# A change to a kernel

A Trainium2 kernel in raw Bass. Each change is traced through the code before it is run; then its result is given, and at the end why.

## The inputs

The reference program's inputs, by name, type and shape:

~~~text
x: float32 [4, 512, 256]
ctx_1024: float32 [4, 64, 256]
L0_xattn_Wv: float32 [256, 256]
L0_xattn_Wk: float32 [256, 256]
L0_xattn_Wq: float32 [256, 256]
L0_xattn_Wo: float32 [256, 256]
L0_xattn_bo: float32 [256]
L0_ffn_router_w: float32 [256, 8]
L0_ffn_router_b: float32 [8]
L0_ffn_w1: float32 [8, 256, 512]
L0_ffn_b1: float32 [8, 512]
L0_ffn_w2: float32 [8, 512, 256]
L0_ffn_b2: float32 [8, 256]
L0_ffn_sw1: float32 [2, 256, 512]
L0_ffn_sb1: float32 [2, 512]
L0_ffn_sw2: float32 [2, 512, 256]
L0_ffn_sb2: float32 [2, 256]
~~~

## The kernel

This version passes the check below. Parts that the changes do not touch are left out, as marked.

~~~python
import numpy as np
import concourse.bass as bass
from concourse import mybir
from contextlib import ExitStack
F32 = mybir.dt.float32
F32R = mybir.dt.float32r
BF16 = mybir.dt.bfloat16
I32 = mybir.dt.int32
U32 = mybir.dt.uint32
ALU = mybir.AluOpType
ACT = mybir.ActivationFunctionType
AX = mybir.AxisListType
P = 128
B, S, D = 4, 512, 256
TOK = B * S
NT = TOK // P
TPB = S // P
L = 64
NH, HD = 16, 16
C = D // P
NJ = NH // 2
RT = 2
HPR = 4
CT = 32
NE, NSH, HF = 8, 2, 512
HC = HF // P
EPS = 1e-5
QT_TOK = 2 * P
NPAIR = NT // 2
W1C, WPE = C * HF, C * HF + HC * D
PIECE = 512
PPE = WPE // PIECE
GRP = 512
NG = TOK // GRP
TPG = GRP // P
CHUNKS = NG * NSH * HC
CPG = NSH * HC
# ... lines 38 to 41 left out
XG_ROWS = FILL_ROW + 2 * P
NXB = 8
NW = 4
EARLY = 7
TILES = (2 * TOK + NE * (P - 1)) // P
NPR = 4
PIECES = [(e, k) for e in range(NE) for k in range(PPE)]
HALF_T, HALF_G = NT // 2, NG // 2
# ... lines 50 to 56 stand in the diff
    mean_w = lay("mean_w", [P, P])
    mask8 = lay("mask8", [P, 8])
    maskK = lay("maskK", [P, HPR])
    maskV = lay("maskV", [P, 2])
    tri = lay("tri", [P, P], BF16)
    ones = lay("ones", [P, P], BF16)
    iota8 = lay("iota8", [P, NE])
    ebase = lay("ebase", [P, NE])
# ... lines 65 to 67 left out
    rs2, nmr = lay("rs2", [P, NT]), lay("nmr", [P, NT])
# ... lines 69 to 81 left out
    return (rb_bc, rws, mean_w, mask8, maskK, maskV, tri, ones, iota8, ebase, ids, st1, mv1, ve1, rs1, st2, mv2, ve2, nm2, rs2, nmr, mx, sm, inv,
# ... lines 83 to 93 left out
def program(nc, ios, keep, scratch):
    (x, xT, ctxT_in, ctx2_in, WqT_in, WkT_in, WvT_in, WoT_in, bo, rw, rb, sb1, sb2, sw, w, b1, b2) = ios
    ident, b1T, b1_in, xg, xg_in, w_hi, w_lo, wraw, xres, row_tab, exp_tab, turn_tab, tabs_ready, acc_stored, over = keep
    xg_d, out = scratch
    with ExitStack() as es:
        def sb(name, shape, dt=F32):
            return es.enter_context(nc.sbuf_tensor(name, shape, dt))
        def sem(name):
            return es.enter_context(nc.semaphore(name))
        (WkT, WvT, ctxT, ctx2, Wq, WqT, xTs, sb2_bc, Kbd, Vbd, QT, Pr, PT, OT, WoT, bo_bc, rows, x2T, routing) = over
        sb("xres_rest", [P, NT * D - NXB * ROW])
        with ExitStack() as later:
            s_free = later.enter_context(nc.sbuf_tensor("s_free", [P, NSH, WPE], F32))
        s_hi = sb("s_hi", [P, NSH, WPE], F32R)
        with ExitStack() as brief:
            sraw = brief.enter_context(nc.sbuf_tensor("sraw", [P, NSH, WPE], F32))
        s_lo = sb("s_lo", [P, NSH, WPE], F32R)
# ... lines 111 to 113 left out
        h_hi = sb("h_hi", [P, 2, GRP], F32R)
        h_lo = sb("h_lo", [P, 2, GRP], F32R)
        sb1T = sb("sb1T", [P, NSH, HC])
        sbh = sb("sbh", [P, D])
        (rb_bc, rws, mean_w, mask8, maskK, maskV, tri, ones, iota8, ebase, ids, st1, mv1, ve1, rs1, st2, mv2, ve2, nm2, rs2, nmr, mx, sm, inv, gates,
# ... lines 119 to 125 left out
        psS = es.enter_context(nc.psum_tensor("psS", [P, 2, RT, 512], F32))
        psP = es.enter_context(nc.psum_tensor("psP", [P, 2, 512], F32))
        psA = es.enter_context(nc.psum_tensor("psA", [P, 512], F32))
        psD = es.enter_context(nc.psum_tensor("psD", [P, 512], F32))
        h_bank = [psS[:, 0, i] for i in range(2)]
        y_bank = [psS[:, 1, i, 0:D] for i in range(2)] + [psP[:, i, 0:D] for i in range(2)]
        xt_bank = [psA, psD]
        gate_bank = [psS[:, 1, 0], psD[:, :]]
        gate_rows = [psS[:, 1, 1], psA[:, :]]
        hT_bank = [psS[:, 1, i] for i in range(2)]
        res_bank = [psP[:, i, 0:D] for i in range(2)]
        x_hi = xt_hi[:, 0].rearrange("p c n -> p (c n)")[:, 0:NX * D].rearrange("p (x c n) -> p x c n", x=NX, c=C)
        x_lo = xt_lo[:, 0].rearrange("p c n -> p (c n)")[:, 0:NX * D].rearrange("p (x c n) -> p x c n", x=NX, c=C)
        hpre = sraw[:, 0, 0:2 * HF].rearrange("p (i n) -> p i n", i=2)
        hb = sraw[:, 0, 2 * HF:4 * HF].rearrange("p (i c n) -> p i c n", i=2, c=HC)
        b2_bc = s_free[:, 0].rearrange("p (e d) -> p e d", e=NE)
        wb2 = s_free[:, 1, 0:NB * D].rearrange("p (i d) -> p i d", i=NB)
        y = xres[:].rearrange("p t d -> p (t d)")[:, NXB * ROW:NXB * ROW + NYB * D].rearrange("p (i d) -> p i d", i=NYB)
        ld_wk, ld_wq, ld_wv, ld_wo, ld_ctx, ld_ctx2 = sem("ld_wk"), sem("ld_wq"), sem("ld_wv"), sem("ld_wo"), sem("ld_ctx"), sem("ld_ctx2")
        ld_x, ld_xT, ld_xT0 = [sem(f"ld_x{b}") for b in range(B)], [sem(f"ld_xT{b}") for b in range(B)], sem("ld_xT0b")
        ld_bo, ld_small, ld_s = sem("ld_bo"), sem("ld_small"), [sem(f"ld_s{s}") for s in range(NSH)]
# ... lines 147 to 153 left out
        pt_psum, pt_sb, ot_psum, ot_sb, att_psum = sem("pt_psum"), sem("pt_sb"), sem("ot_psum"), sem("ot_sb"), sem("att_psum")
        xbo_done, x1_done, x1s_done, sbh_done = sem("xbo_done"), sem("x1_done"), sem("x1s_done"), sem("sbh_done")
        st2_done, mv2_done, ve2_done, pow2_done, rs2_done = sem("st2_done"), sem("mv2_done"), sem("ve2_done"), sem("pow2_done"), sem("rs2_done")
        rows_done, x2t_psum, x2t_sb = sem("rows_done"), sem("x2t_psum"), sem("x2t_sb")
        s_hi_done, s_lo_done = sem("s_hi_done"), sem("s_lo_done")
        xhi_done, xlo_done, h_psum, g_done, hhi_done, hlo_done = sem("xhi_done"), sem("xlo_done"), sem("h_psum"), sem("g_done"), sem("hhi_done"), sem("hlo_done")
        y_psum, acc_done = sem("y_psum"), sem("acc_done")
        gt_psum, gt_sb, gates_psum, gates_read = sem("gt_psum"), sem("gt_sb"), sem("gates_psum"), sem("gates_read")
        route, gap_done, lean_done, ohs_ready, ranks_psum, slots_ready = sem("route"), sem("gap_done"), sem("lean_done"), sem("ohs_ready"), sem("ranks_psum"), sem("slots_ready")
        weights_done, scattered = sem("weights_done"), [[sem(f"scattered{h}_{k}") for k in range(2)] for h in range(2)]
        w_in = [[sem(f"w_in{e}_{i}") for i in range(2)] for e in range(NE)]
        hi_done, lo_done = [sem(f"hi_done{e}") for e in range(NE)], sem("lo_done")
        fill_ready, fill_out = sem("fill_ready"), sem("fill_out")
        y_out = [sem(f"y_out{i}") for i in range(NW)]
        b2_in, in_turn = sem("b2_in"), sem("in_turn")
        xt_psum, x3hi_done, x3lo_done = sem("xt_psum"), sem("x3hi_done"), sem("x3lo_done")
# ... lines 170 to 180 stand in the diff
            first = sum(k for m, k in table.items() if m < n)
            return range(first, first + table.get(n, 0))
        def row(t):
            return rows[t // HALF_T][:, t % HALF_T]
        def x2T_of(t, n=1):
            first = t % HALF_T * P
            return x2T[t // HALF_T][:, :, first:first + n * P]
        @block.sync
        def _(sp):
# ... lines 190 to 196 left out
            for b in range(1, B):
                sp.dma_start(xres[:, b * TPB:(b + 1) * TPB], x[:, b * TPB:(b + 1) * TPB]).then_inc(ld_x[b], 16)
# ... lines 199 to 204 left out
            for s in range(NSH):
# ... lines 206 to 208 left out
            def store(q):
                sp.wait_ge(acc_done, TPG * (q + 1))
                sp.dma_start(out[q * GRP:(q + 1) * GRP, :].rearrange("(t p) d -> p t d", p=P), xres[:, TPG * q:TPG * (q + 1)]).then_inc(acc_stored, 16)
# ... lines 212 to 225 left out
            for e in range(NE):
                r = sp.value_load(fill_i[0:1, e:e + 1], min_val=0, max_val=FILL_ROW - P)
                sp.dma_start(xg_d[bass.ds(r, P), :], filler[:]).then_inc(fill_out, 16)
# ... lines 229 to 236 left out
            def tile_in(t):
# ... lines 238 to 240 left out
                sp.dma_start(xg[:, t % NXB], xg_d[bass.ds(r, P), :]).then_inc(xg_in[t % NXB], 16)
# ... lines 242 to 251 left out
            sp.wait_ge(y_psum, CHUNKS - HC)
# ... lines 253 to 258 left out
        @block.gpsimd
        def _(pool):
# ... lines 261 to 278 left out
            pool.memset(ident[:], 0.0).then_inc(consts, 1)
            pool.wait_ge(consts, 1)
            pool.affine_select(out=ident[:], in_=ident[:], compare_op=ALU.not_equal, fill=1.0, base=0,
                               pattern=[[-1, P]], channel_multiplier=1).then_inc(consts, 1)
            def rstd1(b):
                pool.wait_ge(mv1_done, TPB * (b + 1))
                pool.tensor_tensor(out=ve1[:, b * TPB:(b + 1) * TPB], in0=mv1[:, b * TPB:(b + 1) * TPB, 1], in1=eps[:].to_broadcast([P, TPB]),
                                   op=ALU.add).then_inc(ve1_done, 1)
                pool.wait_ge(ve1_done, b + 1)
                pool.tensor_tensor(out=rs1[:, b * TPB:(b + 1) * TPB], in0=ve1[:, b * TPB:(b + 1) * TPB],
                                   in1=half[:].to_broadcast([P, TPB]), op=ALU.pow).then_inc(rs1_done, 1)
            def add_bias(t):
                pool.wait_ge(st1_done, t + 1)
                pool.tensor_tensor(out=xres[:, t], in0=xres[:, t], in1=bo_bc[:], op=ALU.add).then_inc(xbo_done, 1)
            def constants():
# ... lines 294 to 306 left out
                pool.iota(unused_f[:], pattern=[[0, (TILES + 1) // 2], [P, 2]], base=FILL_ROW, channel_multiplier=0,
                          allow_small_or_imprecise_dtypes=True).then_inc(consts, 1)
                pool.iota(ids[:], pattern=[[P, NT]], base=0, channel_multiplier=1).then_inc(consts, 1)
                pool.wait_ge(consts, 14)
                pool.affine_select(out=tri[:], in_=tri[:], compare_op=ALU.is_ge, fill=-1.0, base=-1,
                                   pattern=[[1, P]], channel_multiplier=-1).then_inc(consts, 1)
                pool.iota(idle[:, :, 0].bitcast(I32), pattern=[[P, 2]], base=TOK + P, channel_multiplier=1).then_inc(consts, 1)
# ... lines 314 to 319 stand in the diff
                if k < 2:
                    unused = xg_d[FILL_ROW + k * P:FILL_ROW + (k + 1) * P, :]
                    pool.dma_start(unused[:, 0:D], filler[:, 0:D]).then_inc(fillers, 16)
                    pool.dma_start(unused[:, D:ROW], idle[:, k]).then_inc(fillers, 16)
                else:
                    pool.dma_start(out[TOK + (k - 2) * P:TOK + (k - 1) * P, :], filler[:, 0:D]).then_inc(fillers, 16)
# ... lines 326 to 332 stand in the diff
                pool.tensor_tensor(out=s_lo[:, s, c], in0=sraw[:, s, c], in1=s_hi[:, s, c].bitcast(F32), op=ALU.subtract).then_inc(s_lo_done, 1)
            def residual(t):
                pool.wait_ge(rows_done, t + 1)
                if t == 0:
                    pool.wait_ge(sbh_done, 2)
                pool.tensor_tensor(out=xres[:, t], in0=xres[:, t], in1=sbh[:], op=ALU.add).then_inc(x1s_done, 1)
            def weigh(h, sign):
                pool.tensor_scalar(out=rows[h][:, :, D + 1], in0=lean[:, h * HALF_T:(h + 1) * HALF_T], scalar1=sign, scalar2=0.5,
                                   op0=ALU.mult, op1=ALU.add).then_inc(weights_done, 1)
# ... lines 342 to 350 stand in the diff
                    pool.tensor_tensor(out=ve2[:, t:t + 2], in0=mv2[:, t:t + 2, 1], in1=eps[:].to_broadcast([P, 2]), op=ALU.add).then_inc(ve2_done, 1)
                    pool.tensor_tensor(out=nm2[:, t:t + 2], in0=mv2[:, t:t + 2, 0], in1=minus[:].to_broadcast([P, 2]), op=ALU.mult).then_inc(ve2_done, 1)
                    pool.wait_ge(ve2_done, t + 2)
# ... lines 354 to 377 stand in the diff
                    pool.wait_ge(slots_ready, 1)
                    pool.wait_ge(weights_done, 1)
                if s >= NT + 4:
                    for t in range(3 * (s - NT - 4), min(3 * (s - NT - 3), HALF_T)):
                        scatter(0, t)
            pool.wait_ge(scattered[0][0], 16 * HALF_T)
            weigh(0, -0.5)
# ... lines 385 to 403 left out
            for t in range(TILES):
                turns = [pool.value_load(turn_tab[0:1, k * TILES + t:k * TILES + t + 1], min_val=16, max_val=16 * (TILES // NW + 2))
                         for k in range(min(max(t - NW, 0), 2))]
                for k, turn in enumerate(turns):
# ... lines 408 to 415 left out
                pool.indirect_dma_start(out, bass.IndirectOffsetOnAxis(ap=xg[:, t % NXB, D:D + 1].bitcast(U32), axis=0),
# ... lines 417 to 419 left out
        @block.scalar
        def _(act):
            A = nc.scalar
            A.dma_start(ctxT[:], ctxT_in).then_inc(ld_ctx, 16)
            A.dma_start(xres[:, 0:TPB], x[:, 0:TPB]).then_inc(ld_x[0], 16)
            A.dma_start(ctx2[:], ctx2_in).then_inc(ld_ctx2, 16)
            act.wait_ge(masks, 6)
            A.activation(warm[:], half[:], ACT.Exp)
            def queries(p):
# ... lines 429 to 431 left out
                A.activation(QT[:, p % 2], psD[:, :].rearrange("p (f n) -> p f n", f=C), ACT.Copy).then_inc(qt_sb, 1)
# ... lines 433 to 436 left out
            for h in range(HPR):
                A.activation(Kbd[:, :, 1:B, h], kt[:, :, 1:B], ACT.Copy, scale=maskK[:, h:h + 1]).then_inc(k_done, 1)
            queries(1)
            for i, bank in enumerate((psA[:, :], psP[:, 1])):
                act.wait_ge(v_psum, i + 1)
                for j in range(2):
                    v = bank.rearrange("p (b h d) -> p (b h) d", b=2, d=2 * HD)[:, :, j * HD:(j + 1) * HD]
                    o = Vbd[:, 2 * i:2 * i + 2].rearrange("p b (h d) -> p (b h) d", d=2 * HD)[:, :, j * HD:(j + 1) * HD]
                    A.activation(o, v, ACT.Copy, scale=maskV[:, j:j + 1]).then_inc(v_done, 1)
            def shared_high(k):
                s, c = k // PPE, slice(k % PPE * PIECE, (k % PPE + 1) * PIECE)
                if k % PPE == 0:
                    act.wait_ge(ld_s[s], 16)
                A.activation(s_hi[:, s, c], sraw[:, s, c], ACT.Copy).then_inc(s_hi_done, 1)
            def x_high(q):
                act.wait_ge(x2t_sb, TPG * (q + 1))
                if q >= 2:
                    act.wait_ge(h_psum, CPG * (q - 1))
                A.activation(xt_hi[:, q % 2], x2T_of(TPG * q, TPG), ACT.Copy).then_inc(xhi_done, 1)
            def high(i):
# ... lines 457 to 461 left out
                A.activation(w_cols(w_hi[:, e], k), w_cols(wraw[e], k), ACT.Copy).then_inc(hi_done[e], 1)
            def tile_high(t):
                act.wait_ge(xt_psum, t + 1)
                if t >= NX:
                    act.wait_ge(hid_psum, t - NX + 1)
                else:
                    act.wait_ge(h_psum, CHUNKS - CPG)
                A.activation(x_hi[:, t % NX], xt_bank[t % 2][:, 0:D].rearrange("p (c n) -> p c n", c=C), ACT.Copy).then_inc(x3hi_done, 1)
# ... lines 470 to 479 stand in the diff
                    if t >= 2:
                        act.wait_ge(att_psum, t - 1)
                    A.activation(OT[:, t % 2], psA[:, D:2 * D].rearrange("p (c n) -> p c n", c=C), ACT.Copy).then_inc(ot_sb, 1)
                if s < NT:
                    if s % TPB == 0:
# ... lines 485 to 502 stand in the diff
                    A.activation(warm[:], half[:], ACT.Gelu)
                    act.wait_ge(ld_small, 16 * 4)
                n = s - FIRST_CHUNK
                if n >= 0:
                    act.wait_ge(h_psum, n + 1)
# ... lines 508 to 517 stand in the diff
                        A.activation(gT[:, HALF_G * h:HALF_G * (h + 1)].rearrange("p q n -> p (q n)"), gate_bank[h][:, 0:HALF_G * P],
                                     ACT.Copy).then_inc(gt_sb, 1)
                    if n in SPLIT_X:
                        x_high(SPLIT_X[n])
                    if n in (3, 10):
                        h = n // 10
                        act.wait_ge(gap_done, h + 1)
                        A.activation(lean[:, h * HALF_T:(h + 1) * HALF_T], gap[:, h * HALF_T:(h + 1) * HALF_T], ACT.Tanh, scale=-0.5).then_inc(lean_done, 1)
                    for i in pieces(HIGHS, n):
                        high(i)
                    if n >= CHUNKS - 2:
                        tile_high(n - CHUNKS + 2)
            act.wait_ge(tabs_ready, 3)
            for t in range(TILES + 1):
                if t + 2 < TILES:
                    tile_high(t + 2)
                if t < TILES:
                    act.wait_ge(hid_psum, t + 1)
                    if t >= 2:
                        act.wait_ge(ht_psum, t - 1)
                    else:
                        act.wait_ge(y_psum, CHUNKS - HC)
                    A.activation(hpre[:, t % 2], h_bank[t % 2], ACT.Copy).then_inc(hpre_done, 1)
                if t >= 1:
                    n = t - 1
                    act.wait_ge(hb_done, n + 1)
                    if n >= 2:
# ... lines 545 to 556 stand in the diff
                        act.wait_ge(b2_in, 16)
                        act.wait_ge(h_psum, CHUNKS)
                    if n >= NB:
                        act.wait_ge(y_done, n - NB + 1)
                    A.activation(wb2[:, n % NB], b2_bc[:, bass.ds(e, 1), :].squeeze(1), ACT.Copy,
                                 scale=xg[:, n % NXB, D + 1:D + 2]).then_inc(wb2_done, 1)
        @block.vector
        def _(dve):
            V = nc.vector
            def stats(t):
                if t % TPB == 0:
                    dve.wait_ge(ld_x[t // TPB], 16)
                V.bn_stats(st1[:, t], xres[:, t]).then_inc(st1_done, 1)
            def aggregate(t):
                dve.wait_ge(st1_done, t + 1)
                V.bn_aggr(mv1[:, t], st1[:, t]).then_inc(mv1_done, 1)
            dve.wait_ge(mean_psum, 1)
            V.tensor_tensor(out=WqT[:], in0=Wq[:], in1=psA[:, 0:D].unsqueeze(1).to_broadcast([P, C, D]), op=ALU.subtract).then_inc(wq_done, 1)
# ... lines 575 to 578 left out
            for t in range(TPB):
                stats(t)
            for t in range(TPB):
                aggregate(t)
# ... lines 583 to 587 left out
            def x_low(q):
                dve.wait_ge(xhi_done, q + 1)
                if q >= 2:
                    dve.wait_ge(h_psum, CPG * (q - 1))
                V.tensor_tensor(out=xt_lo[:, q % 2], in0=x2T_of(TPG * q, TPG), in1=xt_hi[:, q % 2].bitcast(F32),
                                op=ALU.subtract).then_inc(xlo_done, 1)
            def output(q):
                dve.wait_ge(x1s_done, TPG * (q + 1))
                dve.wait_ge(y_psum, CPG * (q + 1))
                for u in range(TPG):
                    V.scalar_tensor_tensor(out=xres[:, TPG * q + u], in0=y_bank[u], scalar=1.0 / NSH, in1=xres[:, TPG * q + u],
                                           op0=ALU.mult, op1=ALU.add).then_inc(acc_done, 1)
            def low(i):
                e, k = PIECES[i]
                dve.wait_ge(hi_done[e], k + 1)
                V.tensor_tensor(out=w_cols(w_lo[:, e], k), in0=w_cols(wraw[e], k), in1=w_cols(w_hi[:, e], k).bitcast(F32),
# ... lines 604 to 671 left out
            def tile_low(t):
# ... lines 673 to 675 left out
                else:
                    dve.wait_ge(h_psum, CHUNKS - CPG)
                V.tensor_tensor(out=x_lo[:, t % NX], in0=xt_bank[t % 2][:, 0:D].rearrange("p (c n) -> p c n", c=C),
                                in1=x_hi[:, t % NX].bitcast(F32), op=ALU.subtract).then_inc(x3lo_done, 1)
            for s in range(FIRST_CHUNK + CHUNKS):
                if s < NT:
                    dve.wait_ge(scores_done, s + 1)
                    v = heads(psS[:, s % 2])
                    V.reduce_max(mx[:, s % 2], v, axis=AX.X).then_inc(max_done, 1)
                if 5 <= s < NT + 5:
# ... lines 686 to 701 stand in the diff
                    dve.wait_ge(xbo_done, t + 1)
                    V.tensor_tensor(out=xres[:, t], in0=psD[:, 0:D], in1=xres[:, t], op=ALU.add).then_inc(x1_done, 1)
                if 1 <= s <= NT:
                    dve.wait_ge(exp_done, s)
                    V.reduce_sum(sm[:, (s - 1) % 2], Pr[:, (s - 1) % NPR], axis=AX.X).then_inc(sum_done, 1)
                if 4 <= s < NT + 4:
                    t = s - 4
                    dve.wait_ge(x1_done, t + 1)
                    V.bn_stats(st2[:, t], xres[:, t]).then_inc(st2_done, 1)
# ... lines 711 to 718 left out
                if CPG < n < CHUNKS and n % CPG == 1:
                    output(n // CPG - 1)
                if 0 <= n < CHUNKS:
                    dve.wait_ge(g_done, n + 1)
                    if n >= 2:
                        dve.wait_ge(y_psum, n - 1)
                    dve.wait_ge(hhi_done, n + 1)
                    V.tensor_tensor(out=h_lo[:, n % 2], in0=g[:, n % 2], in1=h_hi[:, n % 2].bitcast(F32), op=ALU.subtract).then_inc(hlo_done, 1)
# ... lines 727 to 741 left out
                for i in pieces(LOWS, n):
                    low(i)
                if CHUNKS - 2 <= n < CHUNKS:
                    tile_low(n - CHUNKS + 2)
            dve.wait_ge(b1_in, 16)
            dve.wait_ge(tabs_ready, 3)
            for t in range(TILES + 2):
                if 1 <= t <= TILES:
                    n = t - 1
# ... lines 751 to 757 stand in the diff
                    tile_low(t + 2)
                if t == 0:
                    output(NG - 1)
                if 2 <= t:
                    n = t - 2
                    dve.wait_ge(res_psum, n + 1)
                    dve.wait_ge(wb2_done, n + 1)
# ... lines 765 to 768 left out
                    V.scalar_tensor_tensor(out=y[:, n % NYB], in0=res_bank[n % 2], scalar=xg[:, n % NXB, D + 1:D + 2],
                                           in1=wb2[:, n % NB], op0=ALU.mult, op1=ALU.add).then_inc(y_done, 1)
                if 1 <= t <= TILES:
                    n = t - 1
                    dve.wait_ge(g3_done, n + 1)
                    dve.wait_ge(h3hi_done, n + 1)
                    if n < 2:
                        dve.wait_ge(y_psum, CHUNKS - 1 + n)
                    V.tensor_tensor(out=h_lo[:, n % 2], in0=g[:, n % 2], in1=h_hi[:, n % 2].bitcast(F32), op=ALU.subtract).then_inc(h3lo_done, 1)
        @block.tensor
        def _(pe):
            T = nc.tensor
            pe.wait_ge(masks, 1)
            pe.wait_ge(ld_wq, 16)
            for c in range(C):
                last = T.matmul(psA[:, 0:D], mean_w[:], Wq[:, c], start=(c == 0), stop=(c == C - 1))
            last.then_inc(mean_psum, 1)
            pe.wait_ge(ld_wk, 16)
            pe.wait_ge(ld_ctx, 16)
            for f in range(C):
                for c in range(C):
                    last = T.matmul(psP[:, 0, f * D:(f + 1) * D], WkT[:, c, f * P:(f + 1) * P], ctxT[:, c], start=(c == 0), stop=(c == C - 1))
            last.then_inc(k_psum, 1)
            def queries(p):
                if p == 1:
                    pe.wait_ge(ld_xT0, 16)
                elif p % 2 == 0:
                    pe.wait_ge(ld_xT[2 * p // TPB], 16)
                pe.wait_ge(qt_sb, p)
                for f in range(C):
                    for c in range(C):
                        last = T.matmul(psD[:, f * D:(f + 1) * D], WqT[:, c, f * P:(f + 1) * P], xTs[:, c, p * QT_TOK:(p + 1) * QT_TOK],
                                        start=(c == 0), stop=(c == C - 1))
                last.then_inc(qt_psum, 1)
            def scores(t):
                b = t // TPB
# ... lines 805 to 811 left out
                for c in range(C):
                    for r in range(RT):
                        own = slice(r * L, (r + 1) * L)
                        last = T.matmul(psS[:, t % 2, r, c * HPR * L:(c + 1) * HPR * L], QT[own, t // 2 % 2, c, t % 2 * P:(t % 2 + 1) * P],
                                        Kbd[own, c, b].rearrange("p h k -> p (h k)"), start=True, stop=True)
                last.then_inc(scores_done, 1)
# ... lines 818 to 822 left out
            for i, bank in enumerate((psA[:, :], psP[:, 1])):
                for b in range(2 * i, 2 * i + 2):
                    for c in range(C):
                        last = T.matmul(bank[:, b % 2 * D:(b % 2 + 1) * D], ctx2[:, c, b].rearrange("p a k -> p (a k)"), WvT[:, c],
                                        start=(c == 0), stop=(c == C - 1))
                last.then_inc(v_psum, 1)
            queries(1)
            def gate_cols(h):
                pe.wait_ge(x2t_sb, (h + 1) * HALF_T)
                for i in range(HALF_G):
                    for c in range(C):
                        for j in range(TPG):
                            t = TPG * (HALF_G * h + i) + j
                            last = T.matmul(gate_bank[h][CT * j:CT * (j + 1), i * P:(i + 1) * P], rws[:, c], x2T_of(t)[:, c],
                                            start=(c == 0), stop=(c == C - 1))
                last.then_inc(gt_psum, 1)
            def gate_rows_out(h):
                pe.wait_ge(gt_sb, h + 1)
                for i in range(HALF_G):
                    last = T.transpose(gate_rows[h][:, i * P:(i + 1) * P], gT[:, HALF_G * h + i], ident[:])
                last.then_inc(gates_psum, 1)
# ... lines 844 to 850 stand in the diff
                    pe.wait_ge(pt_sb, NT)
# ... lines 852 to 860 stand in the diff
                if t == 0:
                    pe.wait_ge(gates_read, 2)
                elif t == 1:
                    pe.wait_ge(slots_ready, 2)
                else:
                    pe.wait_ge(x3lo_done, t - 1)
                for c in range(C):
                    last = T.transpose(xt_bank[t % 2][:, c * P:(c + 1) * P], xg[:, t % NXB, c * P:(c + 1) * P], ident[:])
                last.then_inc(xt_psum, 1)
# ... lines 870 to 881 stand in the diff
                    if t == 0:
                        pe.wait_ge(ld_wo, 16)
                    pe.wait_ge(ot_sb, t + 1)
                    pe.wait_ge(qt_sb, min(s // 2 + 2, NPAIR))
                    if t >= 1:
                        pe.wait_ge(x1_done, t)
                    for c in range(C):
                        last = T.matmul(psD[:, 0:D], OT[:, t % 2, c], WoT[:, c], start=(c == 0), stop=(c == C - 1))
                    last.then_inc(att_psum, 1)
                if 3 <= s < NT + 3:
                    t = s - 3
# ... lines 893 to 900 stand in the diff
                            last = T.matmul(psA[own, D + c * P:D + (c + 1) * P], Vbd[:, t // TPB, c * P + CT * j:c * P + CT * (j + 1)],
                                            PT[:, t % 2, 4 * (j // 2) + 2 * c + j % 2], start=True, stop=True)
                    last.then_inc(ot_psum, 1)
                if 2 <= s < NT + 2:
                    t = s - 2
                    pe.wait_ge(probs_done, t + 1)
                    if t == 0:
# ... lines 908 to 912 left out
                    for j in range(NJ):
                        last = T.transpose(psP[:, j // 4, j % 4 * P:(j % 4 + 1) * P], Pr[:, t % NPR, 2 * j:2 * j + 2].rearrange("p h k -> p (h k)"), ident[:])
                    last.then_inc(pt_psum, 1)
# ... lines 916 to 922 left out
                if 0 <= n - 2 < CHUNKS - 2:
                    shared_out(n - 2)
                if 0 <= n < CHUNKS:
                    q, e, k = n // CPG, n % CPG // HC, n % HC
                    if n == 0:
                        pe.wait_ge(shift_done, NT - 1)
                        pe.wait_ge(s_lo_done, NSH * PPE)
# ... lines 930 to 936 stand in the diff
                        for a, b in ((s_lo, xt_hi), (s_hi, xt_lo), (s_hi, xt_hi)):
                            last = T.matmul(h_bank[n % 2], a[:, e, wc], b[:, q % 2, c], start=(i == 0), stop=(i == 3 * C - 1))
                            i += 1
                    last.then_inc(h_psum, 1)
                if n == 0:
                    pe.wait_ge(ld_small, 16 * 4)
                    pe.wait_ge(shift_done, NT)
# ... lines 944 to 950 left out
                if n in (3, 10):
# ... lines 952 to 957 left out
                    for t in range((h + 1) * HALF_T):
                        first = max(t, h * HALF_T)
                        T.matmul(psD[:, first * NE:end * NE].rearrange("p (t e) -> p t e", e=NE), ones[:],
                                 ohs[:, t].unsqueeze(1).to_broadcast([P, end - first, NE]), start=(t == 0), stop=False)
                    T.matmul(psD[:, h * HALF_T * NE:(h + 1) * HALF_T * NE], tri[:], ohs[:, h * HALF_T:(h + 1) * HALF_T].rearrange("p t e -> p (t e)"),
                             start=False, stop=True).then_inc(ranks_psum, 1)
                if CHUNKS - 3 <= n < CHUNKS - 1:
                    x_transpose(n - CHUNKS + 3)
            pe.wait_ge(tabs_ready, 3)
            for t in range(TILES + 2):
                if t < 2:
                    shared_out(CHUNKS - 2 + t)
                if t + 2 < TILES:
                    x_transpose(t + 2)
                if t < TILES:
                    e = pe.value_load(exp_tab[0:1, t:t + 1], min_val=0, max_val=NE - 1)
                    pe.wait_ge(x3lo_done, t + 1)
                    if t == 0:
                        pe.wait_ge(lo_done, NE * PPE)
                        for k in range(NE):
                            pe.wait_ge(hi_done[k], PPE)
# ... lines 979 to 985 stand in the diff
                            last = T.matmul(h_bank[t % 2], a[:, t % NX, c], b[:, bass.ds(e, 1), c * HF:(c + 1) * HF].squeeze(1),
                                            start=(k == 0), stop=(k == 3 * C - 1))
                            k += 1
                    last.then_inc(hid_psum, 1)
                if 1 <= t <= TILES:
                    n = t - 1
                    pe.wait_ge(hpre_done, n + 1)
                    if n >= 2:
                        pe.wait_ge(hb_done, n - 1)
                    else:
                        pe.wait_ge(acc_done, NT - TPG + n + 1)
                    for c in range(HC):
                        last = T.transpose(hT_bank[n % 2][:, c * P:(c + 1) * P], hpre[:, n % 2, c * P:(c + 1) * P], ident[:])
                    last.then_inc(ht_psum, 1)
# ... lines 1000 to 1017 stand in the diff
    with ExitStack() as es:
        def sb(name, shape, dt=F32):
            return es.enter_context(nc.sbuf_tensor(name, shape, dt))
        ident = sb("ident", [P, P])
        b1T = sb("b1T", [P, NE, HC])
        row_tab = sb("row_tab", [1, TILES], I32)
        exp_tab = sb("exp_tab", [1, TILES], I32)
        turn_tab = sb("turn_tab", [1, 2 * TILES], I32)
        tabs_ready = es.enter_context(nc.semaphore("tabs_ready"))
        b1_in = es.enter_context(nc.semaphore("routed_b1_in"))
        acc_stored = es.enter_context(nc.semaphore("acc_stored"))
        xg_in = [es.enter_context(nc.semaphore(f"xg_in{i}")) for i in range(NXB)]
        with ExitStack() as first:
            def lay(name, shape, dt=F32):
                return first.enter_context(nc.sbuf_tensor(name, shape, dt))
# ... lines 1033 to 1043 left out
            WkT, WvT, ctxT = lay("WkT", [P, C, D]), lay("WvT", [P, C, D]), lay("ctxT", [P, C, B * L])
            ctx2, Wq, WqT = lay("ctx2", [P, C, B, 2, L]), lay("Wq", [P, C, D]), lay("WqT", [P, C, D])
            fit(2 * WPE, WkT, WvT, ctxT, ctx2, Wq, WqT)
            Kbd, Vbd, QT = lay("Kbd", [P, C, B, HPR, L]), lay("Vbd", [P, B, D]), lay("QT", [P, 2, C, QT_TOK])
            OT, WoT, bo_bc, sb2_bc = lay("OT", [P, 2, C, P]), lay("WoT", [P, C, D]), lay("bo_bc", [P, D]), lay("sb2_bc", [P, NSH, D])
# ... lines 1049 to 1054 left out
        w_hi = sb("w_hi", [P, NE, WPE], F32R)
        sb("end_of_rows_a", [P, HALF_T * ROW - WPE])
        with ExitStack() as second:
            wraw = [second.enter_context(nc.sbuf_tensor(f"wraw{e}", [P, WPE], F32)) for e in range(NE)]
        w_lo = sb("w_lo", [P, NE, WPE], F32R)
        sb("end_of_rows_b", [P, HALF_T * ROW - WPE])
        with ExitStack() as early:
            xres = early.enter_context(nc.sbuf_tensor("xres", [P, NT, D], F32))
        xg = sb("xg", [P, NXB, ROW])
        program(nc, [a[n] for n in ("x", "xT", "ctxT", "ctx2", "Wq", "Wk", "Wv", "Wo", "bo", "rw", "rb", "sb1", "sb2", "sw", "w", "b1", "b2")],
              (ident, b1T, b1_in, xg, xg_in, w_hi, w_lo, wraw, xres, row_tab, exp_tab, turn_tab, tabs_ready, acc_stored, over), (xg_d, out))
def rows_first(a):
    return a.reshape(C, P, -1).transpose(1, 0, 2)
def expert_weights(w1, w2):
    n = w1.shape[0]
    return np.concatenate([w1.reshape(n, C, P, HF).transpose(0, 2, 1, 3).reshape(n, P, C * HF),
                           w2.reshape(n, HC, P, D).transpose(0, 2, 1, 3).reshape(n, P, HC * D)], axis=2)
def kernel(**inputs):
# ... lines 1073 to 1077 left out
    ctxT = rows_first(v["ctx_1024"].reshape(B * L, D).T)
    laid = {
        "x": v["x"].reshape(NT, P, D).transpose(1, 0, 2),
        "xT": rows_first(v["x"].reshape(TOK, D).T),
        "ctxT": ctxT,
        "ctx2": np.stack([ctxT.reshape(P, C, B, L)] * 2, axis=3),
        "Wq": rows_first(v[X + "Wq"].T), "Wk": rows_first(v[X + "Wk"].T), "Wv": rows_first(v[X + "Wv"].T), "Wo": rows_first(v[X + "Wo"].T),
# ... lines 1085 to 1087 left out
        "sb1": v[F + "sb1"].reshape(NSH, HC, P).transpose(2, 0, 1),
# ... lines 1089 to 1091 left out
        "b1": v[F + "b1"].reshape(NE, HC, P).transpose(2, 0, 1),
# ... lines 1093 to 1102 left out
    return r.results[0]["out"][:TOK].reshape(B, S, D)
~~~

## The check

Each version is built for the chip and then run in the instruction-level simulator with its race detector on. The run must end, and the outputs must be finite and agree with the reference within bounds. A version can fail by a data race, a semaphore race, a deadlock, NaN or inf, wrong values, a read of memory that it has not written, or a refusal by the build. The simulator fills memory that was never written with NaN and refuses most reads of bytes that still belong to an earlier tile. The race detector takes semaphore waits and drains, with what follows from them, as order. Queue order serves between TensorE's matmuls and transposes, except in the row-tile case below; on another engine it does not order a compute instruction's write after an earlier compute instruction's read, whatever the distance. It also counts as data races, when nothing orders them, two engines on one PSUM bank and 32-partition quadrant, reads included; two matmuls from different row tiles of one tiling mode into one bank and quadrant; and two Pool instructions in which different Q7 cores both read or both write the same 16 partitions, the cores being counted from each operand's start partition. A wait on an engine's compute instruction covers its earlier compute instructions. Most reads of SBUF or PSUM bytes last written under another tensor's name are refused, padding included.

## Change 1, to the kernel above

~~~diff
--- before.py
+++ after.py
@@ -50,7 +50,7 @@
 NYB, NX, NB = 6, 3, 3
 SPLIT_X = {5: 1, 10: 2, 18: 3}
 HIGHS = {2: 2, 3: 2, 4: 2, 6: 2, 7: 1, 8: 2, 9: 2, 11: 2, 12: 2, 13: 2, 14: 1, 19: 2, 20: 2, 23: 2, 24: 2, 27: 2, 28: 2}
-LOWS = {5: 1, 6: 2, 7: 2, 10: 1, 14: 1, 15: 2, 16: 2, 17: 1, 18: 1, 19: 2, 20: 2, 21: 2, 22: 2, 23: 2, 24: 2, 25: 1, 26: 2, 28: 2, 29: 2}
+LOWS = {5: 1, 6: 2, 7: 2, 9: 1, 10: 1, 14: 2, 15: 2, 16: 1, 17: 1, 18: 1, 19: 2, 20: 2, 21: 2, 22: 2, 23: 2, 24: 1, 25: 1, 26: 2, 28: 2, 29: 2}
 def routing_constants(lay):
     rb_bc = lay("rb_bc", [P, NE])
     rws = lay("rws", [P, C, CT])
@@ -170,11 +170,15 @@
         hid_psum, hpre_done, ht_psum, hb_done = sem("hid_psum"), sem("hpre_done"), sem("ht_psum"), sem("hb_done")
         g3_done, h3hi_done, h3lo_done, res_psum, y_done = sem("g3_done"), sem("h3hi_done"), sem("h3lo_done"), sem("res_psum"), sem("y_done")
         wb2_done = sem("wb2_done")
-        block = es.enter_context(nc.Block())
+        block = es.enter_context(nc.Block(no_gpsimd_drain=True))
         def heads(t):
             return t.rearrange("p r (h k) -> p (r h) k", k=L)
         def w_cols(t, k):
             return t[:, k * PIECE:(k + 1) * PIECE]
+        def rows_at(s):
+            return range(s - 7, NT) if s == NT + 5 else range(max(s - 7, 0), s - 6) if s < NT + 5 else ()
+        def x2T_at(s):
+            return range(s - 8, NT) if s == NT + 6 else range(max(s - 8, 0), s - 7) if s < NT + 6 else ()
         def four(t):
             return t.rearrange("p (c n) -> p c n", c=HC)
         def pieces(table, n):
@@ -314,6 +318,7 @@
                 pool.iota(filler[:, D:D + 1].bitcast(I32), pattern=[[0, 1]], base=TOK, channel_multiplier=1).then_inc(consts, 1)
                 for i in range(2):
                     pool.tensor_copy(rows[i][:, :, D].bitcast(I32), ids[:, i * HALF_T:(i + 1) * HALF_T]).then_inc(consts, 1)
+            bias_at = [0, 4, 7, 9, 11, 13, 15, NT]
             def fill_unused(k):
                 if k == 0:
                     pool.wait_ge(consts, 19)
@@ -326,7 +331,8 @@
             constants()
             rstd1(0)
             pool.wait_ge(ld_bo, 16)
-            add_bias(0)
+            for t in range(bias_at[0], bias_at[1]):
+                add_bias(t)
             def shared_low(k):
                 pool.wait_ge(s_hi_done, k + 1)
                 s, c = k // PPE, slice(k % PPE * PIECE, (k % PPE + 1) * PIECE)
@@ -342,9 +348,9 @@
             def scatter(k, t):
                 pool.indirect_dma_start(xg_d, bass.IndirectOffsetOnAxis(ap=slots[:, k, t:t + 1], axis=0),
                                         row(t), None).then_inc(scattered[t // HALF_T][k], 16)
-            for s in range(NT + 9):
-                if s % TPB == 0 and 0 < s < NT:
-                    rstd1(s // TPB)
+            for s in range(NT + 10):
+                if s in (1, 3, 5):
+                    rstd1(s // 2 + 1)
                 if s % 2 == 0 and 5 <= s - 1 < NT + 5:
                     t = s - 6
                     pool.wait_ge(mv2_done, t + 2)
@@ -354,24 +360,25 @@
                     pool.tensor_tensor(out=rs2[:, t:t + 2], in0=ve2[:, t:t + 2], in1=half[:].to_broadcast([P, 2]), op=ALU.pow).then_inc(pow2_done, 1)
                     pool.wait_ge(pow2_done, t // 2 + 1)
                     pool.tensor_tensor(out=nmr[:, t:t + 2], in0=nm2[:, t:t + 2], in1=rs2[:, t:t + 2], op=ALU.mult).then_inc(rs2_done, 1)
-                if s + 1 < NT:
-                    add_bias(s + 1)
-                if s == 6:
+                if 1 <= s < len(bias_at) - 1:
+                    for t in range(bias_at[s], bias_at[s + 1]):
+                        add_bias(t)
+                if s == 8:
                     pool.wait_ge(ld_small, 16 * 4)
                     pool.tensor_tensor(out=sbh[:], in0=sb2_bc[:, 0], in1=sb2_bc[:, 1], op=ALU.add).then_inc(sbh_done, 1)
                     pool.wait_ge(sbh_done, 1)
                     pool.tensor_scalar(out=sbh[:], in0=sbh[:], scalar1=1.0 / NSH, scalar2=None, op0=ALU.mult).then_inc(sbh_done, 1)
-                if 8 <= s < 13:
-                    fill_unused(s - 8)
-                if 3 <= s < 3 + NSH * PPE:
-                    shared_low(s - 3)
+                if 12 <= s < 17:
+                    fill_unused(s - 12)
+                if 5 <= s < 5 + NSH * PPE:
+                    shared_low(s - 5)
                 if 1 <= s <= NT:
                     t = s - 1
                     pool.wait_ge(inv_done, t + 1)
                     pool.tensor_tensor(out=Pr[:, t % NPR], in0=Pr[:, t % NPR], in1=inv[:, t % 2].unsqueeze(2).to_broadcast([P, NH, L]),
                                        op=ALU.mult).then_inc(probs_done, 1)
-                if s >= 9:
-                    residual(s - 9)
+                if s >= 10:
+                    residual(s - 10)
                 if s == NT + 4:
                     pool.wait_ge(lean_done, 1)
                     weigh(0, 0.5)
@@ -470,10 +477,10 @@
             for s in range(FIRST_CHUNK + CHUNKS):
                 if s % 2 == 0 and 2 <= s // 2 + 1 < NPAIR:
                     queries(s // 2 + 1)
-                if 7 <= s < NT + 7:
-                    t = s - 7
-                    act.wait_ge(x2t_psum, t + 1)
-                    A.activation(x2T_of(t), psA[:, 0:D].rearrange("p (c n) -> p c n", c=C), ACT.Copy).then_inc(x2t_sb, 1)
+                for t in x2T_at(s):
+                    act.wait_ge(x2t_psum, x2T_at(s)[-1] + 1)
+                    A.activation(x2T_of(t), psA[:, (t - x2T_at(s)[0]) * D:(t - x2T_at(s)[0] + 1) * D].rearrange("p (c n) -> p c n", c=C),
+                                 ACT.Copy).then_inc(x2t_sb, 1)
                 if 3 <= s < NT + 3:
                     t = s - 3
                     act.wait_ge(ot_psum, t + 1)
@@ -485,18 +492,17 @@
                         act.wait_ge(rs1_done, s // TPB + 1)
                     act.wait_ge(shift_done, s + 1)
                     A.activation(Pr[:, s % NPR], Pr[:, s % NPR], ACT.Exp, scale=rs1[:, s:s + 1]).then_inc(exp_done, 1)
+                for t in rows_at(s):
+                    act.wait_ge(rs2_done, t // 2 + 1)
+                    A.activation(row(t)[:, 0:D], xres[:, t], ACT.Identity, scale=rs2[:, t:t + 1], bias=nmr[:, t:t + 1]).then_inc(rows_done, 1)
                 if 2 <= s < NT + 2:
                     t = s - 2
                     act.wait_ge(pt_psum, t + 1)
                     if t >= 2:
                         act.wait_ge(ot_psum, t - 1)
                     A.activation(PT[:, t % 2].rearrange("p (a j) n -> p a (j n)", a=2), psP[:], ACT.Copy).then_inc(pt_sb, 1)
-                if 6 <= s < NT + 6:
-                    t = s - 6
-                    act.wait_ge(rs2_done, t // 2 + 1)
-                    A.activation(row(t)[:, 0:D], xres[:, t], ACT.Identity, scale=rs2[:, t:t + 1], bias=nmr[:, t:t + 1]).then_inc(rows_done, 1)
-                if 2 <= s < 2 + NSH * PPE:
-                    shared_high(s - 2)
+                if 3 <= s < 3 + NSH * PPE:
+                    shared_high(s - 3)
                 if s == NT - 2:
                     x_high(0)
                 if s == NT:
@@ -508,10 +514,10 @@
                     if n >= 2:
                         act.wait_ge(hlo_done, n - 1)
                     bias = sb1T[:, n % CPG // HC, n % HC:n % HC + 1]
-                    A.activation(g[:, n % 2], h_bank[n % 2], ACT.Gelu, bias=bias).then_inc(g_done, 1)
                     if n >= 2:
                         act.wait_ge(y_psum, n - 1)
                     A.activation(h_hi[:, n % 2], h_bank[n % 2], ACT.Gelu, bias=bias).then_inc(hhi_done, 1)
+                    A.activation(g[:, n % 2], h_bank[n % 2], ACT.Gelu, bias=bias).then_inc(g_done, 1)
                     if n in (0, 7):
                         h = n // 7
                         act.wait_ge(gt_psum, h + 1)
@@ -545,12 +551,12 @@
                         act.wait_ge(h3lo_done, n - 1)
                     else:
                         act.wait_ge(hlo_done, CHUNKS - 1 + n)
-                    A.activation(four(g[:, n % 2]), hb[:, n % 2], ACT.Gelu).then_inc(g3_done, 1)
                     if n >= 2:
                         act.wait_ge(res_psum, n - 1)
                     else:
                         act.wait_ge(y_psum, CHUNKS - 1 + n)
                     A.activation(four(h_hi[:, n % 2]), hb[:, n % 2], ACT.Gelu).then_inc(h3hi_done, 1)
+                    A.activation(four(g[:, n % 2]), hb[:, n % 2], ACT.Gelu).then_inc(g3_done, 1)
                     e = act.value_load(exp_tab[0:1, n:n + 1], min_val=0, max_val=NE - 1)
                     act.wait_ge(xg_in[n % NXB], 16 * (n // NXB + 1))
                     if n == 0:
@@ -686,16 +692,17 @@
                     t = s - 5
                     dve.wait_ge(st2_done, t + 1)
                     V.bn_aggr(mv2[:, t], st2[:, t]).then_inc(mv2_done, 1)
-                if s + TPB < NT:
-                    stats(s + TPB)
                 if s < NT:
                     if s >= NPR:
                         dve.wait_ge(pt_psum, s - NPR + 1)
                     dve.wait_ge(max_done, s + 1)
                     V.tensor_tensor(out=Pr[:, s % NPR], in0=v, in1=mx[:, s % 2].unsqueeze(2).to_broadcast([P, NH, L]),
                                     op=ALU.subtract).then_inc(shift_done, 1)
-                if s + TPB < NT:
-                    aggregate(s + TPB)
+                if s < B - 1:
+                    for t in range(TPB * (s + 1), TPB * (s + 2)):
+                        stats(t)
+                    for t in range(TPB * (s + 1), TPB * (s + 2)):
+                        aggregate(t)
                 if 4 <= s < NT + 4:
                     t = s - 4
                     dve.wait_ge(att_psum, t + 1)
@@ -751,7 +758,7 @@
                     e = dve.value_load(exp_tab[0:1, n:n + 1], min_val=0, max_val=NE - 1)
                     dve.wait_ge(ht_psum, n + 1)
                     if n >= 2:
-                        dve.wait_ge(h3hi_done, n - 1)
+                        dve.wait_ge(g3_done, n - 1)
                     V.tensor_tensor(out=hb[:, n % 2], in0=four(hT_bank[n % 2]),
                                     in1=b1T[:, bass.ds(e, 1), :].squeeze(1).unsqueeze(2).to_broadcast([P, HC, P]), op=ALU.add).then_inc(hb_done, 1)
                 if t + 2 < TILES:
@@ -844,7 +851,7 @@
             def shared_out(m):
                 q, e, k = m // CPG, m % CPG // HC, m % HC
                 wc = slice(W1C + k * D, W1C + (k + 1) * D)
-                pe.wait_ge(hlo_done, m + 1)
+                pe.wait_ge(hhi_done, m + 1)
                 if m == 0:
                     pe.wait_ge(gt_sb, 1)
                     pe.wait_ge(gates_read, 1)
@@ -852,9 +859,11 @@
                 for u in range(TPG):
                     if m % CPG == 0 and q >= 1:
                         pe.wait_ge(acc_done, TPG * (q - 1) + u + 1)
-                    for i, (a, b) in enumerate(((h_hi, s_lo), (h_lo, s_hi), (h_hi, s_hi))):
-                        last = T.matmul(y_bank[u], a[:, m % 2, u * P:(u + 1) * P], b[:, e, wc],
-                                        start=(m % CPG == 0 and i == 0), stop=(m % CPG == CPG - 1 and i == 2))
+                    for i, b in enumerate((s_lo, s_hi)):
+                        T.matmul(y_bank[u], h_hi[:, m % 2, u * P:(u + 1) * P], b[:, e, wc], start=(m % CPG == 0 and i == 0), stop=False)
+                pe.wait_ge(hlo_done, m + 1)
+                for u in range(TPG):
+                    last = T.matmul(y_bank[u], h_lo[:, m % 2, u * P:(u + 1) * P], s_hi[:, e, wc], start=False, stop=(m % CPG == CPG - 1))
                 last.then_inc(y_psum, 1)
             def x_transpose(t):
                 pe.wait_ge(xg_in[t % NXB], 16 * (t // NXB + 1))
@@ -870,12 +879,12 @@
             for s in range(FIRST_CHUNK + CHUNKS):
                 if s + 1 < NT:
                     scores(s + 1)
-                if 7 <= s < NT + 7:
-                    t = s - 7
+                for t in x2T_at(s):
                     pe.wait_ge(rows_done, t + 1)
                     pe.wait_ge(ot_sb, min(s - 3, NT))
+                    first = (t - x2T_at(s)[0]) * D
                     for c in range(C):
-                        last = T.transpose(psA[:, c * P:(c + 1) * P], row(t)[:, c * P:(c + 1) * P], ident[:])
+                        last = T.transpose(psA[:, first + c * P:first + (c + 1) * P], row(t)[:, c * P:(c + 1) * P], ident[:])
                     last.then_inc(x2t_psum, 1)
                 if 4 <= s < NT + 4:
                     t = s - 4
@@ -893,8 +902,8 @@
                     pe.wait_ge(pt_sb, t + 1)
                     if t == 0:
                         pe.wait_ge(v_done, 4)
-                    if t >= 4:
-                        pe.wait_ge(x2t_sb, t - 3)
+                    if t >= 5:
+                        pe.wait_ge(x2t_sb, t - 4)
                     for c in range(C):
                         for j in range(TPB):
                             own = slice(CT * j, CT * (j + 1))
@@ -930,7 +939,7 @@
                     if n % CPG == 0:
                         pe.wait_ge(xlo_done, q + 1)
                     if n >= 2:
-                        pe.wait_ge(hhi_done, n - 1)
+                        pe.wait_ge(g_done, n - 1)
                     i = 0
                     for c in range(C):
                         wc = slice(c * HF + k * P, c * HF + (k + 1) * P)
@@ -979,7 +988,7 @@
                     if t >= 2:
                         pe.wait_ge(hpre_done, t - 1)
                     else:
-                        pe.wait_ge(hhi_done, CHUNKS - 1 + t)
+                        pe.wait_ge(g_done, CHUNKS - 1 + t)
                     k = 0
                     for c in range(C):
                         for a, b in ((x_hi, w_lo), (x_lo, w_hi), (x_hi, w_hi)):
@@ -1000,18 +1009,21 @@
                 if 2 <= t:
                     n = t - 2
                     e = pe.value_load(exp_tab[0:1, n:n + 1], min_val=0, max_val=NE - 1)
-                    pe.wait_ge(h3lo_done, n + 1)
+                    pe.wait_ge(h3hi_done, n + 1)
                     if n >= 2:
                         pe.wait_ge(y_done, n - 1)
                     else:
                         pe.wait_ge(acc_done, NT - 2 + n + 1)
-                    k = 0
                     for c in range(HC):
-                        for a, b in ((h_hi, w_lo), (h_lo, w_hi), (h_hi, w_hi)):
-                            last = T.matmul(res_bank[n % 2], a[:, n % 2, c * P:(c + 1) * P],
-                                            b[:, bass.ds(e, 1), C * HF + c * D:C * HF + (c + 1) * D].squeeze(1),
-                                            start=(k == 0), stop=(k == 3 * HC - 1))
-                            k += 1
+                        for b in (w_lo, w_hi):
+                            T.matmul(res_bank[n % 2], h_hi[:, n % 2, c * P:(c + 1) * P],
+                                     b[:, bass.ds(e, 1), C * HF + c * D:C * HF + (c + 1) * D].squeeze(1),
+                                     start=(c == 0 and b is w_lo), stop=False)
+                    pe.wait_ge(h3lo_done, n + 1)
+                    for c in range(HC):
+                        last = T.matmul(res_bank[n % 2], h_lo[:, n % 2, c * P:(c + 1) * P],
+                                        w_hi[:, bass.ds(e, 1), C * HF + c * D:C * HF + (c + 1) * D].squeeze(1),
+                                        start=False, stop=(c == HC - 1))
                     last.then_inc(res_psum, 1)
 def build(nc, a, out):
     xg_d = nc.dram_tensor("xg_d", [XG_ROWS, ROW], F32, kind="Internal").ap()
~~~

### Trace

**Step 1. The diff in order.**
- LOWS: four DVE `low` pieces move (n=9, 14, 16, 24).
- Block: `no_gpsimd_drain=True`. New helpers `rows_at`, `x2T_at`.
- Pool: `bias_at` batches `add_bias`. `rstd1` moves to s=1,3,5, sbh to s=8, `fill_unused` to 12..16, `shared_low` to 5..12, and `residual` to s-10 with 26 trips.
- ACT: x2T reads and row writes come one step later, with a pair at the end. Rows now precede PT, and `shared_high` runs at 3..10. `h_hi` is written before `g`, in both phases.
- DVE: stats and aggregates are batched at s=0,1,2. hb reuse waits on `g3_done`.
- PE: `shared_out` and the routed second matmul are split into h_hi and h_lo parts. x2T pairs into psA. h_bank reuse waits on `g_done`.

**Step 2. LOWS.** The new cumulative counts are 1,3,5,6,7 (n=5,6,7,9,10), then 9,11,12,13,14 (n=14..18), 16,18,20,22,24 (19..23), 25,26,28 (24,25,26), 30,32 (28,29). The total of 32 equals `len(PIECES)`. The highs reach 8 by n=6, 15 by n=9, 20 by n=14, 28 by n=24 and 32 by n=28. Each low therefore finds its high at or before its own n. `low` keeps `dve.wait_ge(hi_done[e], k + 1)`, so no early read arises.

**Step 3. Helper ranges.** With NT=16, `rows_at(6)` is range(0,0), empty. `rows_at(7)` gives 0, `rows_at(20)` gives 13, and `rows_at(21)` gives 14,15. `x2T_at(8)` gives 0, `x2T_at(21)` gives 13, `x2T_at(22)` gives 14,15, and later steps give `()`. Every tile appears once, and `[-1]` is evaluated only on nonempty ranges.

**Step 4. psA, a shared bank.** Can PE overwrite x2T data that ACT still reads? PE writes tile t after `rows_done, t + 1`. ACT writes row t in iteration t+7, and in that iteration the x2T read of t-1 comes first; the wait covers it. At s=20, `ot_sb` is capped at 16 and would not cover the read of tile 11 in iteration 19, but `rows_done` 13 does.

At s=22 the transposes fill columns 0:256 and 256:512. Columns D:2D held OT; `ot_sb` 16 says all were read. ACT waits for `x2t_psum` 16 before reading either, so no engine reads the bank during tile 15's transpose. `rows_done` 15 and 16 again cover the read of tile 13.

**Step 5. OT writes into the same bank.** At PE step s, t=s-3. For s=8, t=5 waits `x2t_sb` 1, the read of tile 0 just transposed. For s=18, t=15 waits 11, the read of tile 10. At s=7, t=4 needs no such wait, since no x2T was written. The preceding OT read is covered by the attention's `ot_sb, t + 1`. No collision remains here.

**Step 6. Does the later row schedule close a cycle?** Take s=8. PE wants `rows_done` 1 from ACT iteration 7. That wants `rs2_done` 1 from Pool iteration 6, which wants `mv2_done` 2 from DVE iteration 6, whose tile 1 comes through x1 in DVE 5 and attention in PE 5.

Along this chain, PE s waits on ACT s-1, which waits on Pool s-1 at latest, then DVE s-1, then PE s-1. On ACT, rows before PT delays `pt_sb`. PE needs that only in its next iteration, and `rs2` does not need it. At the end, ACT 21 needs rs2 pair 14 from Pool 20, placed before the `lean_done` wait. The chain always goes backwards.

**Step 7. Batched statistics.** DVE s=0 handles 4..7, s=1 handles 8..11, s=2 handles 12..15. `bias_at` gives 0..3 before the loop, then 4-6, 7-8, 9-10, 11-12, 13-14, 15. Pool s=2 needs `st1_done` 9 (DVE 1), and Pool s=4 needs 13 (DVE 2). `rstd1(1)`, `(2)`, `(3)` need mv1 8, 12, 16 from DVE 0, 1, 2. ACT wants them at s=4, 8, 12.

Does DVE in steps 0..2 wait on a later Pool item? The printed waits are on scores, exp, the x loads (`ld_x`) and DVE's own counts; some inverse lines are left out. In-place bias keeps `st1_done, t + 1`, and DVE's x1 keeps `xbo_done`.

Removing aggregates from steps 3..11 also removes own-engine waits. Steps 12..15 of the old code had none either, while running the same softmax instructions, and mx to shift keeps `max_done, s + 1`.

**Step 8. Other Pool shifts.** `shared_low(0)` at s=5 uses `shared_high(0)` from ACT 3; the last, 7, is at s=12 from ACT 10, making `s_lo_done` 8. sbh at s=8 precedes `residual(0)` at s=10. Residuals cover 0..15 at s=10..25. Scatters start at s=20 with tiles 0..2 and end at 22 with 6,7, while `residual(10)` has already waited for `rows_done` 11. For s=23..25 the scatter range is empty.

**Step 9. h_hi before g.** ACT has `hlo_done, n - 1` before both writes, so DVE's reads of old g and h_hi are over; `y_psum, n - 1` covers PE's reads before h_hi. h_bank's last reader is now g, and PE waits `g_done, n - 1`, then `g_done` 31 and 32 for routed t=0,1. DVE waits for both g and h_hi.

In the routed phase, hb's last reader is g, matched by `g3_done, n - 1`. Old h_hi is released by `res_psum, n - 1` and `h3lo_done, n - 1`. Each changed release has moved to the last reader.

**Step 10. Split matmuls.** `shared_out` uses four distinct banks. For m%8=0 the first s_lo matmul has start=True, and s_hi and h_lo accumulate. By the PSUM page, a start clears only its bank and written quadrants, so interleaving four banks loses nothing. h_lo is read after `hlo_done, m + 1`, and the final matmul carries `y_psum`. Per-bank `acc_done` precedes the first write of a new group.

Routed: start occurs only at c=0 with w_lo, 8 hi matmuls then 4 lo, all in `res_bank[n % 2]`. The products match the old twelve. DVE's h_lo reuse at trip t has `res_psum, t - 1` beforehand; that result needs h3lo from trip t-1, not the current one.

**Step 11. Gates and overlays.** gate_cols(0) needs x2t_sb 8, from ACT 15. gate_cols(1) needs 16, from ACT 22, where the x2T reads open the iteration. FIRST_CHUNK is left out; for these two counts s=15 or 16 for n=0 both suit. `gate_rows_out(1)` into psA waits `gt_sb` 2, which follows those reads on ACT. The hidden waits of `high(i)` guarding overlaid tensors cannot be checked.

**Step 12. Drain flag.** Outputs leave by Pool DMAs whose closing waits are in omitted lines 417-419. The Trainium skill does not say what the block's Pool drain adds. No later instruction in the printed code reuses the memory.

**Step 13. Weighing.** No printed line yields a fault. The riskiest access is the paired x2T write across all of psA at s=22; `ot_sb` 16, `rows_done` 15 and ACT's wait for `x2t_psum` 16 close it. What risk is left lies in the hidden overlay waits and the drain flag. The forecast is a pass.

Verdict before the run: it passes the check (chance of passing: 86 in 100).

### Result

The version passed the check. It also gave the right result on a Trainium2 chip.

## Why change 1 passed

A near version failed with a data race:

~~~text
PsumBankConflict: PSUM bank conflict (core 0): PE WRITE(psA) and the earlier Activation READ(psA) both use PSUM bank 6, partitions 0-31, and nothing orders them: the earlier instruction is Activation instruction #130 and engine PE is only synchronized with Activation instructions through #126.
Prior Instruction I-2382 : ACT Activation wait:S[x2t_psum]>=15 out=[dt.float32@x2T_b_set+768:[[2048, 128], [1024, 2], [1, 128]]] in=[dt.float32@psA_set:[[512, 128], [1, 256]], 0, 1, 0] func=ActivationFunctionType.Copy  update:S[x2t_sb]++1
[cut]
~~~

From that version to this one:

~~~diff
--- before.py
+++ after.py
@@ -479,5 +479,5 @@
                     queries(s // 2 + 1)
                 for t in x2T_at(s):
-                    act.wait_ge(x2t_psum, t + 1)
+                    act.wait_ge(x2t_psum, x2T_at(s)[-1] + 1)
                     A.activation(x2T_of(t), psA[:, (t - x2T_at(s)[0]) * D:(t - x2T_at(s)[0] + 1) * D].rearrange("p (c n) -> p c n", c=C),
                                  ACT.Copy).then_inc(x2t_sb, 1)
~~~

The riskiest place is the paired transpose at s = 22. `x2T_at(22)` gives tiles 14 and 15, and PE writes tile 14 into `psA` columns 0 to 255 and tile 15 into columns 256 to 511. These are different bytes, but both lie in one PSUM bank. The message and the PSUM page give the deciding rule: two engines may not use one bank and quadrant at once, reads included.

The line that keeps it right is `act.wait_ge(x2t_psum, x2T_at(s)[-1] + 1)`. It makes ACT wait for 16 before its first read, so tile 15's transposes are finished.

The near version had `act.wait_ge(x2t_psum, t + 1)`, which let ACT read tile 14 at 15. The message shows that read: `wait:S[x2t_psum]>=15`, `psA` columns 0 to 255, `update:S[x2t_sb]++1`. The message does not name the write, but the repair does: raising ACT's wait from 15 to 16 adds only tile 15's transposes to what the read waits for, and that alone removed the race. PE's waits before that write, `rows_done` 16 and `ot_sb` 16, are both met by ACT work that precedes the read, so nothing orders them.

PE's write of tile 14 is ordered after ACT's read of tile 13. ACT iteration 21 reads tile 13 first and then writes rows 14 and 15, and PE waits for `rows_done` 15. For single tiles, `x2T_at(s)[-1] + 1` equals `t + 1`.

The trace in hindsight. The forecast was right. Step 4 decided it: it asked about the bank rather than the bytes and closed the pair with ACT's wait for `x2t_psum` 16, the only wait that the near version lacked. Step 1 says that four `low` pieces move; four entries of `LOWS` change, and 14 of the 32 pieces run at an earlier n. Step 2 has one false count: "15 by n=9". `HIGHS` sums to 13 by n=9 and reaches 15 at n=11; the lows, 6 at n=9, still stay behind. Steps 7 and 11 left inverse waits, `FIRST_CHUNK` and overlay guards on left-out lines. Step 12 assumed the closing waits of the Pool DMAs, and it names only those DMAs although SP's `store(q)` also writes `out`. The pass settles these for the checker, and the chip run gave the right result.

To carry over. When two tiles are packed into disjoint columns of one PSUM bank, check that the reader's first wait counts the last write of the group, and that the writer's next wait covers the last read of the previous group.
